# A change to a kernel

A Trainium2 kernel in raw Bass. Each change is traced through the code before it is run; then its result is given, and at the end why.

## The inputs

The reference program's inputs, by name, type and shape:

~~~text
dense_ctx: float32 [1024, 16]
ids: int32 [1024, 32]
tbl_0: float32 [1000, 64]
tbl_1: float32 [125000, 64]
tbl_2: float32 [1000, 64]
tbl_3: float32 [1250, 64]
tbl_4: float32 [1000, 64]
tbl_5: float32 [125000, 64]
tbl_6: float32 [1250, 64]
tbl_7: float32 [1000, 64]
tbl_8: float32 [1250, 64]
tbl_9: float32 [1000, 64]
tbl_10: float32 [12500, 64]
tbl_11: float32 [1000, 64]
tbl_12: float32 [12500, 64]
tbl_13: float32 [1250, 64]
tbl_14: float32 [1250, 64]
tbl_15: float32 [1250, 64]
tbl_16: float32 [12500, 64]
tbl_17: float32 [125000, 64]
tbl_18: float32 [1000, 64]
tbl_19: float32 [1250, 64]
tbl_20: float32 [1000, 64]
tbl_21: float32 [12500, 64]
tbl_22: float32 [1000, 64]
tbl_23: float32 [1000, 64]
tbl_24: float32 [12500, 64]
tbl_25: float32 [1000, 64]
tbl_26: float32 [12500, 64]
tbl_27: float32 [1000, 64]
tbl_28: float32 [1250, 64]
tbl_29: float32 [12500, 64]
tbl_30: float32 [1000, 64]
tbl_31: float32 [1000, 64]
W_top1: float32 [512, 512]
b_top1: float32 [512]
W_top2: float32 [512, 256]
b_top2: float32 [256]
W_top3: float32 [256, 1]
L0_rec_kernel: float32 [64, 496, 64]
~~~

## The kernel

This version passes the check below.

~~~python
import concourse.bass as bass
from concourse import mybir
from contextlib import ExitStack
BATCH, FIELDS, EMBED, CTX = 1024, 32, 64, 16
H1, H2 = 512, 256
P = 128
BT = BATCH // P
HALVES = 2
HB = BATCH // HALVES
FIRST = [0] * (FIELDS + 1)
for _c in range(1, FIELDS):
    FIRST[_c + 1] = FIRST[_c] + (_c + 1) // 2
TILES = FIRST[FIELDS]
BANK_TILES = P // 2
BANKS = TILES // BANK_TILES
GROUP = 4
BANK_GROUPS = BANK_TILES // 4
GROUP = 4
GROUPS = TILES // GROUP
SPARE = [c for c in range(1, FIELDS, 2)]
HT = BT // HALVES
C0 = 24
CHUNK = 8
CHUNKS = TILES // CHUNK
K_SLOTS = -(-FIRST[C0] // CHUNK)
LATE_PAIRS = list(range(C0 // 2, FIELDS // 2))
LATE_BANKS = [b for b in range(BANKS) if (b + 1) * BANK_TILES > FIRST[C0]]
LENT = len(LATE_PAIRS) + len(LATE_BANKS)
OWN_SLOTS = K_SLOTS - LENT
RAW_SLOTS = 4
ROW_SLOTS = 4
MOV_SLOTS = 4
PSUM_SLOTS = 6
PROD_SLOTS = 16
STEPS = ([(c, (0,)) for c in range(1, C0)] + [(c, (1,)) for c in range(1, C0)]
         + [(c, (0, 1)) for c in range(C0, FIELDS)])
LOADS = ([(f, (0,)) for f in range(C0)] + [(f, (1,)) for f in range(C0)]
         + [(f, (0, 1)) for f in range(C0, FIELDS)])
LOAD_OF = [LOADS.index(step) for step in STEPS]
UNITS = []
for _s, (_c, _halves) in enumerate(STEPS):
    _parts = [(n, h) for n in range(FIRST[_c], FIRST[_c + 1]) for h in _halves]
    UNITS += [(_s, _parts[i:i + 2]) for i in range(0, len(_parts), 2)]
UNIT_OF = {part: u for u, (_, parts) in enumerate(UNITS) for part in parts}
FIRST_UNIT = [next(u for u, (s, _) in enumerate(UNITS) if s == step) for step in range(len(STEPS))] + [len(UNITS)]
CHUNK_FIRST = [min(UNIT_OF[part] for part in UNIT_OF if part[0] // CHUNK == k) for k in range(CHUNKS)]
CHUNK_LAST = [max(UNIT_OF[part] for part in UNIT_OF if part[0] // CHUNK == k) for k in range(CHUNKS)]
def ring(uses, size):
    at, taken, owner, place = {}, {}, [None] * size, 0
    for name, width in uses:
        place = -(-place // width) * width % size
        at[name] = place
        taken[name] = sorted({n for n in owner[place:place + width] if n is not None})
        owner[place:place + width] = [name] * width
        place = (place + width) % size
    return at, taken
PAIR_OF = [s if c == 1 or c % 2 == 0 else s - 1 for s, (c, _) in enumerate(STEPS)]
MOV_AT, MOV_TAKES = ring([(s, len(halves)) for s, (_, halves) in enumerate(STEPS)], MOV_SLOTS)
ROW_AT, ROW_TAKES = ring([(n // 2, len(LOADS[n][1])) for n in range(0, len(LOADS), 2)], ROW_SLOTS)
PROD_AT, PROD_TAKES = ring([(u, len(parts)) for u, (_, parts) in enumerate(UNITS)], PROD_SLOTS)
def plan():
    after = [[] for _ in range(len(UNITS) + 8)]
    def put(u, *step):
        after[max(u, 0)].append(step)
    pair_at = field_at = lo_at = copy_at = 0
    for s, (c, halves) in enumerate(STEPS):
        first = FIRST_UNIT[s]
        free = max([FIRST_UNIT[n + 1] + 1 for n in MOV_TAKES[s]], default=0)
        waits_for_gather = c <= PACED[halves[0]]
        pair_lead, lo_lead, field_lead, copy_lead = (0, 0, 0, 0) if waits_for_gather else LEAD[0 if c < 8 else len(halves)]
        if PAIR_OF[s] == s:
            pair_at = max(first - pair_lead, pair_at)
            put(pair_at, "pair", s)
            lo_at = max(first - lo_lead, pair_at, copy_at)
            put(lo_at, "lo", s)
        field_at = max(first - field_lead, min(free, first), field_at, pair_at)
        copy_at = max(first - copy_lead, field_at, lo_at)
        put(field_at, "field", s)
        put(copy_at, "copy", s)
    for k in range(CHUNKS):
        at = CHUNK_FIRST[k] - CHUNK_LEAD[k >= K_SLOTS]
        if k >= K_SLOTS:
            at = max(at, CHUNK_LAST[k - OWN_SLOTS] + 2)
        put(at, "round", k)
        put(at + 1 if at > 0 else 0, "finish", k)
    for g in range(GROUPS):
        for h in range(HALVES):
            u = UNIT_OF[GROUP * g + GROUP - 1, h]
            both = len(STEPS[UNITS[u][0]][1]) == 2
            u += SUM_LAG[both][h]
            put(min(u, len(UNITS)), "sum", g, h)
            if g % BANK_GROUPS == BANK_GROUPS - 1:
                put(min(u, len(UNITS)), "read", g // BANK_GROUPS, h)
    order = []
    for u in range(len(after)):
        order += after[u]
        if u < len(UNITS):
            order.append(("tile", u))
    return order
PACED = (4, 0)
SUM_LAG = {False: (3, 3), True: (3, 5)}
LEAD = {0: (9, 8, 7, 7), 1: (5, 4, 4, 3), 2: (9, 8, 7, 6)}
CHUNK_LEAD = (10, 20)
ORDER = plan()
NUMBER = {}
for _step in ORDER:
    NUMBER[_step] = sum(1 for k in NUMBER if k[0] == _step[0]) + 1
PSUM_USES = [step for step in ORDER if step[0] in ("tile", "pair")]
PSUM_AT, PSUM_TAKES = ring([(step, len(UNITS[step[1]][1] if step[0] == "tile" else STEPS[step[1]][1]))
                            for step in PSUM_USES], PSUM_SLOTS)
CTX_TILES = [FIRST[c + 1] - 1 for c in SPARE]
assert [k[1] for k in ORDER if k[0] == "field"] == list(range(len(STEPS)))
assert [k[1] for k in ORDER if k[0] == "finish"] == list(range(CHUNKS))
def rows_count(load):
    return 16 * HT * sum(len(LOADS[n][1]) for n in range(load % (2 * ROW_SLOTS), load + 1, 2 * ROW_SLOTS))
def own(c):
    return slice(64 * (c % 2), 64 * (c % 2) + 64)
def spans(halves):
    return slice(halves[0] * HB, (halves[-1] + 1) * HB)
def build(nc, ids, tables, kmat, ctx_t, w1, b1, w2, b2, w3, out):
    f32, f32r, i32 = mybir.dt.float32, mybir.dt.float32r, mybir.dt.int32
    ALU, ACT = mybir.AluOpType, mybir.ActivationFunctionType
    ctx = ExitStack()
    with ctx:
        def sb(name, shape, dt=f32):
            return ctx.enter_context(nc.sbuf_tensor(name, shape, dt))
        def sem(name):
            return ctx.enter_context(nc.semaphore(name))
        with nc.sbuf_tensor("k_lent", [P, LENT, CHUNK * P], f32r) as k_lent:
            pass
        late_pairs = sb("late_pairs", [P, len(LATE_PAIRS), BATCH])
        late_z = sb("late_z", [P, len(LATE_BANKS), BATCH])
        idx = sb("idx", [P, BT * FIELDS], i32)
        rows = sb("rows", [P, ROW_SLOTS * HT, 2, EMBED])
        k_raw = sb("k_raw", [P, RAW_SLOTS, CHUNK * P])
        pair_lo = sb("pair_lo", [P, BATCH])
        k_own = sb("k_own", [P, OWN_SLOTS, CHUNK * P], f32r)
        mov_hi = sb("mov_hi", [P, MOV_SLOTS * HB], f32r)
        mov_lo = sb("mov_lo", [P, MOV_SLOTS * HB], f32r)
        early_pairs = sb("early_pairs", [P, LATE_PAIRS[0], BATCH])
        prod = sb("prod", [P, PROD_SLOTS * HB])
        early_z = sb("early_z", [P, LATE_BANKS[0], BATCH])
        ident = sb("ident", [P, P])
        pick = sb("pick", [P, 62])
        w3_sb = sb("w3_sb", [P, H2 // P])
        b1_sb = sb("b1_sb", [P, H1 // P])
        b2_sb = sb("b2_sb", [P, H2 // P])
        w1_sb = k_raw[:, :, :].rearrange("p s c -> p (s c)")[:, 0:BANKS * H1].rearrange("p (k f) -> p k f", f=H1)
        w2_sb = rows[:, :, :, :].rearrange("p t f j -> p (t f j)")[:, 0:H1 // P * H2].rearrange(
            "p (k f) -> p k f", f=H2)
        layers = prod[:, :].rearrange("p (k b) -> p k b", b=BATCH)
        h1 = layers[:, 0:H1 // P, :]
        h2 = layers[:, H1 // P:(H1 + H2) // P, :]
        y_sb = layers[0:1, (H1 + H2) // P, :]
        psum = ctx.enter_context(nc.psum_tensor("psum", [P, 8, HB], f32))
        z_ps = psum[:, PSUM_SLOTS:PSUM_SLOTS + HALVES, :]
        def k_slot(k):
            return k_lent[:, k, :] if k < LENT else k_own[:, (k - LENT) % OWN_SLOTS, :]
        def pair(k, halves):
            place = early_pairs[:, k, :] if k < LATE_PAIRS[0] else late_pairs[:, k - LATE_PAIRS[0], :]
            return place[:, spans(halves)]
        def z_bank(bank, half):
            place = early_z[:, bank, :] if bank < LATE_BANKS[0] else late_z[:, bank - LATE_BANKS[0], :]
            return place[:, spans((half,))]
        def slot(step, width):
            return psum[:, PSUM_AT[step]:PSUM_AT[step] + width // HB, :].rearrange("p h b -> p (h b)")
        idx_loaded = sem("idx_loaded")
        rows_loaded = [sem(f"rows_loaded{s}") for s in range(2 * ROW_SLOTS)]
        raw_loaded = [sem(f"raw_loaded{s}") for s in range(RAW_SLOTS)]
        small_loaded = sem("small_loaded")
        w1_loaded = sem("w1_loaded")
        w2_loaded = sem("w2_loaded")
        ctx_loaded = sem("ctx_loaded")
        last_ctx_loaded = sem("last_ctx_loaded")
        ident_blank = sem("ident_blank")
        pick_blank = sem("pick_blank")
        consts_set = sem("consts_set")
        k_hi_done = sem("k_hi_done")
        k_lo_done = sem("k_lo_done")
        pair_turned = sem("pair_turned")
        pair_done = sem("pair_done")
        pair_hi_done = sem("pair_hi_done")
        pair_lo_done = sem("pair_lo_done")
        mov_hi_done = sem("mov_hi_done")
        mov_lo_done = sem("mov_lo_done")
        tile_done = sem("tile_done")
        prod_done = sem("prod_done")
        summed = sem("summed")
        z_done = sem("z_done")
        h1_ps_done = sem("h1_ps_done")
        h1_done = sem("h1_done")
        h2_ps_done = sem("h2_ps_done")
        h2_done = sem("h2_done")
        y_ps_done = sem("y_ps_done")
        y_done = sem("y_done")
        stored = sem("stored")
        block = ctx.enter_context(nc.Block())
        @block.sync
        def _(sp):
            def load_chunk(k):
                for half in (slice(0, 64), slice(64, 128)):
                    sp.dma_start(k_raw[half, k % RAW_SLOTS, :],
                                 kmat[:, k * CHUNK * P:(k + 1) * CHUNK * P]).then_inc(raw_loaded[k % RAW_SLOTS], 16)
            sp.dma_start(idx[:, :], ids).then_inc(idx_loaded, 16)
            for k in range(RAW_SLOTS):
                load_chunk(k)
            for dst, src in ((w3_sb[:, :], w3), (b1_sb[:, :], b1), (b2_sb[:, :], b2)):
                sp.dma_start(dst, src).then_inc(small_loaded, 16)
            for step in ORDER:
                if step[0] == "finish" and step[1] + RAW_SLOTS < CHUNKS:
                    sp.wait_ge(k_lo_done, step[1] + 1)
                    load_chunk(step[1] + RAW_SLOTS)
                if step[0] == "read":
                    bank, h = step[1:]
                    sp.wait_ge(z_done, NUMBER[step])
                    for n, tile in enumerate(CTX_TILES):
                        if tile // BANK_TILES == bank:
                            row = 32 * (tile % GROUP) + 2 * (tile % BANK_TILES // GROUP) + 1
                            sp.dma_start(z_bank(bank, h)[row:row + 1, :], ctx_t[n:n + 1, spans((h,))]).then_inc(
                                last_ctx_loaded if bank == BANKS - 1 else ctx_loaded, 16)
                if step == ("finish", CHUNKS - 1):
                    sp.wait_ge(k_lo_done, CHUNKS)
                    sp.dma_start(w1_sb, w1.rearrange("(k p) f -> p k f", p=P)).then_inc(w1_loaded, 16)
                if step == ("pair", PAIR_OF[-1]):
                    sp.wait_ge(pair_turned, NUMBER[step])
                    sp.dma_start(w2_sb, w2.rearrange("(k p) f -> p k f", p=P)).then_inc(w2_loaded, 16)
            sp.wait_ge(y_done, HALVES)
            sp.dma_start(out.rearrange("b one -> one b"), y_sb).then_inc(stored, 16)
            sp.wait_ge(stored, 16)
        @block.gpsimd
        def _(pool):
            def gather(load):
                f, halves = LOADS[load]
                for old in ROW_TAKES[load // 2]:
                    pool.wait_ge(pair_turned, old + 1)
                for n, t in enumerate(range(halves[0] * HT, (halves[-1] + 1) * HT)):
                    nc.gpsimd.indirect_dma_start(
                        out=rows[:, ROW_AT[load // 2] * HT + n, load % 2, :], out_offset=None, in_=tables[f],
                        in_offset=bass.IndirectOffsetOnAxis(ap=idx[:, f * BT + t:f * BT + t + 1], axis=0),
                    ).then_inc(rows_loaded[load % (2 * ROW_SLOTS)], 16)
            pool.wait_ge(idx_loaded, 16)
            gather(0)
            gather(1)
            nc.gpsimd.memset(ident[:, :], 0.0).then_inc(ident_blank, 1)
            pool.wait_ge(ident_blank, 1)
            nc.gpsimd.affine_select(out=ident[:, :], in_=ident[:, :], compare_op=ALU.not_equal, fill=1.0, base=0,
                                    pattern=[[-1, P]], channel_multiplier=1).then_inc(consts_set, 1)
            for load in range(2, len(LOADS)):
                gather(load)
        @block.tensor
        def _(pe):
            def wait_slot(step):
                for old in PSUM_TAKES[step]:
                    pe.wait_ge(prod_done if old[0] == "tile" else pair_done, NUMBER[old])
            def transpose_pair(step):
                load, halves = LOAD_OF[step[1]] // 2 * 2, STEPS[step[1]][1]
                for n in (load, load + 1):
                    pe.wait_ge(rows_loaded[n % (2 * ROW_SLOTS)], rows_count(n))
                wait_slot(step)
                width = HB * len(halves)
                for n in range(HT * len(halves)):
                    two_fields = rows[:, ROW_AT[load // 2] * HT + n, :, :].rearrange("p f j -> p (f j)")
                    last = nc.tensor.transpose(slot(step, width)[:, n * P:(n + 1) * P], two_fields, ident[:, :])
                last.then_inc(pair_turned, 1)
            def make_tile(step):
                u = step[1]
                s, parts = UNITS[u]
                if u == FIRST_UNIT[s]:
                    pe.wait_ge(mov_hi_done, 2 * (s + 1))
                    pe.wait_ge(mov_lo_done, 2 * (s + 1))
                for k in sorted({tile // CHUNK for tile, _ in parts}):
                    if u == CHUNK_FIRST[k]:
                        pe.wait_ge(k_lo_done, k + 1)
                wait_slot(step)
                for n, (tile, h) in enumerate(parts):
                    k_tile = k_slot(tile // CHUNK)[:, tile % CHUNK * P:(tile % CHUNK + 1) * P]
                    bank = psum[:, PSUM_AT[step] + n, :]
                    field = MOV_AT[s] + STEPS[s][1].index(h)
                    b = slice(field * HB, (field + 1) * HB)
                    nc.tensor.matmul(bank, k_tile, mov_hi[:, b], start=True, stop=False)
                    last = nc.tensor.matmul(bank, k_tile, mov_lo[:, b], start=False, stop=True)
                last.then_inc(tile_done, 1)
            def sum_group(step):
                group, h = step[1:]
                t = group % BANK_GROUPS
                if t == 0 and group:
                    pe.wait_ge(z_done, NUMBER["read", group // BANK_GROUPS - 1, h])
                pe.wait_ge(prod_done, UNIT_OF[GROUP * group + GROUP - 1, h] + 1)
                for g in range(GROUP):
                    part = (GROUP * group + g, h)
                    place = PROD_AT[UNIT_OF[part]] + UNITS[UNIT_OF[part]][1].index(part)
                    last = nc.tensor.matmul(z_ps[32 * g:32 * g + 32, h, :], pick[:, 30 - 2 * t:62 - 2 * t],
                                            prod[:, place * HB:(place + 1) * HB],
                                            start=t == 0, stop=t == BANK_GROUPS - 1)
                last.then_inc(summed, 1)
            pe.wait_ge(consts_set, 3)
            for step in ORDER:
                if step[0] == "pair":
                    transpose_pair(step)
                if step[0] == "tile":
                    make_tile(step)
                if step[0] == "sum":
                    sum_group(step)
            def layer1(half, m, k):
                return nc.tensor.matmul(psum[:, 4 * half + m, :], w1_sb[:, k, m * P:(m + 1) * P],
                                        z_bank(k, half), start=k == 0, stop=k == BANKS - 1)
            pe.wait_ge(w1_loaded, 16)
            pe.wait_ge(prod_done, len(UNITS))
            pe.wait_ge(ctx_loaded, 16 * HALVES * sum(t // BANK_TILES < BANKS - 1 for t in CTX_TILES))
            for m in range(H1 // P):
                for k in range(BANKS - 1):
                    layer1(0, m, k)
            pe.wait_ge(last_ctx_loaded, 16 * HALVES * sum(t // BANK_TILES == BANKS - 1 for t in CTX_TILES))
            for m in range(H1 // P):
                layer1(0, m, BANKS - 1).then_inc(h1_ps_done, 1)
            for m in range(H1 // P):
                for k in range(BANKS):
                    last = layer1(1, m, k)
                last.then_inc(h1_ps_done, 1)
            pe.wait_ge(w2_loaded, 16)
            pe.wait_ge(small_loaded, 3 * 16)
            for half in range(HALVES):
                pe.wait_ge(h1_done, H1 // P * (half + 1))
                for m in range(H2 // P):
                    for k in range(H1 // P):
                        last = nc.tensor.matmul(psum[:, 4 * half + m, :], w2_sb[:, k, m * P:(m + 1) * P],
                                                h1[:, k, spans((half,))], start=k == 0, stop=k == H1 // P - 1)
                    last.then_inc(h2_ps_done, 1)
            pe.wait_ge(h2_done, HALVES * H2 // P)
            for k in range(H2 // P):
                for half in range(HALVES):
                    last = nc.tensor.matmul(psum[32 * half:32 * half + 1, 4 * half + 2, :], w3_sb[:, k:k + 1],
                                            h2[:, k, spans((half,))], start=k == 0, stop=k == H2 // P - 1)
                    if k == H2 // P - 1:
                        last.then_inc(y_ps_done, 1)
        @block.scalar
        def _(act):
            def round_chunk(k):
                act.wait_ge(raw_loaded[k % RAW_SLOTS], 32 * (k // RAW_SLOTS + 1))
                if k >= K_SLOTS:
                    act.wait_ge(tile_done, CHUNK_LAST[k - OWN_SLOTS] + 1)
                nc.scalar.copy(k_slot(k), k_raw[:, k % RAW_SLOTS, :]).then_inc(k_hi_done, 1)
            def keep_pair(step):
                c, halves = STEPS[step[1]]
                act.wait_ge(pair_turned, NUMBER[step])
                if c // 2 in LATE_PAIRS:
                    act.wait_ge(tile_done, CHUNK_LAST[LATE_PAIRS.index(c // 2)] + 1)
                nc.scalar.copy(pair(c // 2, halves), slot(step, HB * len(halves))).then_inc(pair_done, 1)
            def round_pair(s):
                c, halves = STEPS[s]
                act.wait_ge(pair_done, NUMBER["pair", s])
                if s:
                    act.wait_ge(mov_lo_done, 2 * s)
                nc.scalar.copy(pair_lo[:, 0:HB * len(halves)].bitcast(f32r),
                               pair(c // 2, halves)).then_inc(pair_hi_done, 1)
            def round_field(s):
                c, halves = STEPS[s]
                act.wait_ge(pair_done, NUMBER["pair", PAIR_OF[s]])
                if MOV_TAKES[s]:
                    act.wait_ge(tile_done, FIRST_UNIT[MOV_TAKES[s][-1] + 1])
                b = slice(MOV_AT[s] * HB, MOV_AT[s] * HB + HB * len(halves))
                for half in (slice(0, 64), slice(64, 128)):
                    nc.scalar.copy(mov_hi[half, b], pair(c // 2, halves)[own(c), :]).then_inc(mov_hi_done, 1)
            def copy_lo(s):
                c, halves = STEPS[s]
                act.wait_ge(pair_lo_done, NUMBER["pair", PAIR_OF[s]])
                width = HB * len(halves)
                b = slice(MOV_AT[s] * HB, MOV_AT[s] * HB + width)
                for half in (slice(0, 64), slice(64, 128)):
                    nc.scalar.copy(mov_lo[half, b], pair_lo[own(c), 0:width]).then_inc(mov_lo_done, 1)
            def read_bank(step):
                bank, h = step[1:]
                act.wait_ge(summed, NUMBER["sum", BANK_GROUPS * (bank + 1) - 1, h])
                nc.scalar.copy(z_bank(bank, h), z_ps[:, h, :]).then_inc(z_done, 1)
            for step in ORDER:
                if step[0] == "round":
                    round_chunk(step[1])
                if step[0] == "pair":
                    keep_pair(step)
                if step[0] == "lo":
                    round_pair(step[1])
                if step[0] == "field":
                    round_field(step[1])
                if step[0] == "copy":
                    copy_lo(step[1])
                if step[0] == "read":
                    read_bank(step)
            act.wait_ge(small_loaded, 3 * 16)
            for half in range(HALVES):
                for m in range(H1 // P):
                    act.wait_ge(h1_ps_done, H1 // P * half + m + 1)
                    nc.scalar.activation(h1[:, m, spans((half,))], psum[:, 4 * half + m, :], ACT.Relu,
                                         bias=b1_sb[:, m:m + 1]).then_inc(h1_done, 1)
            for half in range(HALVES):
                for m in range(H2 // P):
                    act.wait_ge(h2_ps_done, H2 // P * half + m + 1)
                    nc.scalar.activation(h2[:, m, spans((half,))], psum[:, 4 * half + m, :], ACT.Relu,
                                         bias=b2_sb[:, m:m + 1]).then_inc(h2_done, 1)
            for half in range(HALVES):
                act.wait_ge(y_ps_done, half + 1)
                nc.scalar.copy(y_sb[:, spans((half,))], psum[32 * half:32 * half + 1, 4 * half + 2, :]).then_inc(y_done, 1)
        @block.vector
        def _(dve):
            def finish_chunk(k):
                dve.wait_ge(k_hi_done, k + 1)
                lo = k_slot(k)[64:128, :]
                nc.vector.tensor_tensor(lo, k_raw[64:128, k % RAW_SLOTS, :], lo.bitcast(f32),
                                        ALU.subtract).then_inc(k_lo_done, 1)
            def finish_pair(s):
                c, halves = STEPS[s]
                dve.wait_ge(pair_hi_done, NUMBER["pair", s])
                lo = pair_lo[:, 0:HB * len(halves)]
                nc.vector.tensor_tensor(lo, pair(c // 2, halves), lo,
                                        ALU.subtract).then_inc(pair_lo_done, 1)
            def multiply(step):
                u = step[1]
                s, parts = UNITS[u]
                c, halves = STEPS[s]
                dve.wait_ge(tile_done, u + 1)
                if u == FIRST_UNIT[s]:
                    dve.wait_ge(pair_done, NUMBER["pair", PAIR_OF[s]])
                if PROD_TAKES[u]:
                    dve.wait_ge(summed, max(NUMBER["sum", tile // GROUP, h]
                                            for old in PROD_TAKES[u] for tile, h in UNITS[old][1]))
                width = HB * len(parts)
                dst = prod[:, PROD_AT[u] * HB:PROD_AT[u] * HB + width]
                src = slot(step, width)
                r = parts[0][0] - FIRST[c]
                if len(halves) == 2:
                    nc.vector.tensor_tensor(dst, src, pair(r, halves), ALU.mult).then_inc(prod_done, 1)
                else:
                    fields = early_pairs[:, r:r + len(parts), spans(halves)]
                    nc.vector.tensor_tensor(dst.rearrange("p (n b) -> p n b", b=HB), src.rearrange("p (n b) -> p n b", b=HB),
                                            fields, ALU.mult).then_inc(prod_done, 1)
            nc.vector.memset(pick[:, :], 0.0).then_inc(pick_blank, 1)
            dve.wait_ge(pick_blank, 1)
            nc.vector.memset(pick[0:64, 30:31], 1.0).then_inc(consts_set, 1)
            nc.vector.memset(pick[64:128, 31:32], 1.0).then_inc(consts_set, 1)
            for step in ORDER:
                if step[0] == "finish":
                    finish_chunk(step[1])
                if step[0] == "lo":
                    finish_pair(step[1])
                if step[0] == "tile":
                    multiply(step)
def kernel(ids, dense_ctx, W_top1, b_top1, W_top2, b_top2, W_top3, L0_rec_kernel, **tables):
    import numpy as np
    import concourse.bacc as bacc
    from concourse.bass_utils import run_bass_kernel_spmd
    slots, spare = [], []
    for c in range(1, FIELDS):
        for r in range(c + c % 2):
            if r < c:
                slots.append(r * FIELDS - r * (r + 1) // 2 + c - r - 1)
            else:
                spare.append(len(slots))
                slots.append(-1)
    kept = np.array([s for s, p in enumerate(slots) if p >= 0])
    pair = np.array([p for p in slots if p >= 0])
    K = np.asarray(L0_rec_kernel)
    kmat = np.zeros((EMBED, len(slots), EMBED), K.dtype)
    kmat[:, kept] = K[:, pair]
    tile = np.arange(len(slots)) // 2
    place = P * (tile // BANK_TILES) + 32 * (tile % GROUP) + 2 * (tile % BANK_TILES // GROUP) + np.arange(len(slots)) % 2
    W1 = np.asarray(W_top1)
    w1 = np.zeros_like(W1)
    w1[place[kept]] = W1[pair]
    w1[place[np.array(spare)]] = W1[len(pair):]
    arrays = {
        "ids": np.ascontiguousarray(np.asarray(ids).reshape(BT, P, FIELDS).transpose(1, 2, 0).reshape(P, FIELDS * BT)),
        "kmat": kmat.reshape(EMBED, -1),
        "ctx_t": np.ascontiguousarray(np.asarray(dense_ctx).T),
        "w1": w1,
        "b1": np.ascontiguousarray(np.asarray(b_top1).reshape(-1, P).T),
        "w2": np.ascontiguousarray(np.asarray(W_top2)),
        "b2": np.ascontiguousarray(np.asarray(b_top2).reshape(-1, P).T),
        "w3": np.ascontiguousarray(np.asarray(W_top3).reshape(-1, P).T),
    }
    for f in range(FIELDS):
        arrays[f"tbl_{f}"] = np.ascontiguousarray(np.asarray(tables[f"tbl_{f}"]))
    nc = bacc.Bacc("TRN2", target_bir_lowering=False, num_devices=1)
    ap = {name: nc.dram_tensor(f"{name}_dram", a.shape, mybir.dt.from_np(a.dtype), kind="ExternalInput").ap()
          for name, a in arrays.items()}
    out = nc.dram_tensor("y_dram", (BATCH, 1), mybir.dt.float32, kind="ExternalOutput").ap()
    build(nc, ap["ids"], [ap[f"tbl_{f}"] for f in range(FIELDS)], ap["kmat"], ap["ctx_t"],
          ap["w1"], ap["b1"], ap["w2"], ap["b2"], ap["w3"], out)
    result = run_bass_kernel_spmd(nc, [{f"{name}_dram": a for name, a in arrays.items()}], core_ids=[0])
    return result.results[0]["y_dram"]
~~~

## The check

Each version is built for the chip and then run in the instruction-level simulator with its race detector on. The run must end, and the outputs must be finite and agree with the reference within bounds. A version can fail by a data race, a semaphore race, a deadlock, NaN or inf, wrong values, a read of memory that it has not written, or a refusal by the build. The simulator fills memory that was never written with NaN and refuses most reads of bytes that still belong to an earlier tile.

## Change 1, to the kernel above

~~~diff
--- before.py
+++ after.py
@@ -32,10 +32,13 @@
 MOV_SLOTS = 4
 PSUM_SLOTS = 6
 PROD_SLOTS = 16
-STEPS = ([(c, (0,)) for c in range(1, C0)] + [(c, (1,)) for c in range(1, C0)]
-         + [(c, (0, 1)) for c in range(C0, FIELDS)])
-LOADS = ([(f, (0,)) for f in range(C0)] + [(f, (1,)) for f in range(C0)]
-         + [(f, (0, 1)) for f in range(C0, FIELDS)])
+BLENDED = 2
+BLEND_AT = 10
+FIELD_PAIRS = [(k, (0,)) for k in range(BLEND_AT)] + [(k, (1,)) for k in range(BLENDED)]
+FIELD_PAIRS += [(k, (0,)) for k in range(BLEND_AT, C0 // 2)]
+FIELD_PAIRS += [(k, (1,)) for k in range(BLENDED, C0 // 2)] + [(k, (0, 1)) for k in range(C0 // 2, FIELDS // 2)]
+STEPS = [(c, halves) for k, halves in FIELD_PAIRS for c in (2 * k, 2 * k + 1) if c]
+LOADS = [(f, halves) for k, halves in FIELD_PAIRS for f in (2 * k, 2 * k + 1)]
 LOAD_OF = [LOADS.index(step) for step in STEPS]
 UNITS = []
 for _s, (_c, _halves) in enumerate(STEPS):
~~~

### Trace

1. The diff has one hunk.
   - `STEPS` and `LOADS` are now derived from `FIELD_PAIRS`: pairs 0-9 half 0, pairs 0-1 half 1, pairs 10-11 half 0, pairs 2-11 half 1, pairs 12-15 both halves.
   - `BLENDED` and `BLEND_AT` are new names.
   - Tensor sizes, instructions and semaphores are untouched. `UNITS`, `ORDER`, `NUMBER`, the rings and all wait values are recomputed.

2. Do gathers still match transposes? There are 28 pairs, 24 of width 1 and then 4 of width 2, the same width sequence as before, so `ROW_AT` and `rows_count` keep their values. Step 19 is (1,(1,)). `LOADS.index` gives 21, `load` becomes 20, which is field 0 half 1, and `ROW_AT[10]` holds it. Its pair number is 11, as `old + 1` in `gather` expects. `if c` drops only field 0, and `PAIR_OF` finds each odd c directly after its even partner. Closed by `range(load % (2 * ROW_SLOTS), load + 1, 2 * ROW_SLOTS)`.

3. First units by hand: c=1..4 half 0 at 0,1,2,3; c=17 at 40, c=18 at 45, c=19 at 50. Then c=1,2,3 half 1 at 55,56,57; c=20 to 23 half 0 at 58,63,69,75; c=4 half 1 at 81, c=5 at 82, c=6 at 84, c=7 at 86, c=8 at 88.

4. Can the larger leads for c < 8 put a step before something it needs? With (pair, lo, field, copy) positions:
   - s=18: field 46, copy 47.
   - s=19: 46, 47, 48, 48.
   - s=20: 47, 48, 49, 49.
   - s=21: field 51 (slot of s=17 free at 51), copy 51.
   - s=22: 53, 54, 56, 56, since s=18 frees at 56.
   - s=26: 72, 73, 74, 74.
   - s=29: field 82, before its first unit 86.
   - s=30: 83, 84, 84, 85.

   Every field and copy precedes its first tile, and the field positions never fall, so the order assertion holds. `lo_at` includes `copy_at`, so `pair_lo` is overwritten only after the copies counted by `mov_lo_done, 2 * s`.

5. Is a `mov_hi` slot rewritten under a live matmul? s=22 takes s=18 and waits `tile_done` at `FIRST_UNIT[19]`=55, meaning units 0-54, all of c=19. The skill's TensorE page states that matmuls complete in program order, so this count is sufficient. `mov_lo` is written later on the same engine, after that wait.

6. Does the product read a pair that is absent? Half 1 c=3 reads pairs 0 and 1 half 1, pair numbers 11 and 12. c=20 half 0 reads up to pair 9 and waits for pair 10 half 0, number 13; c=22 waits 14. `pair_done` counts in-order ScalarE copies, so an earlier pair is included. The last early step, c=23 half 1, likewise has pairs 0-11 of its half. Closed by `dve.wait_ge(pair_done, NUMBER["pair", PAIR_OF[s]])`.

7. Could a four-tile group be split by the blend and hold `prod` slots for long? `FIRST[20]`=100 and `FIRST[4]`=4 are both multiples of 4. Half 0 stops at a full group 24; half 1 stops at full group 0. Group 0 half 1 ends at unit 57, summed at position 60; its 55-57 slots return about eight units later, from 63. Thus `summed` is supplied earlier in `ORDER`.

8. Do the two accumulations collide? `z_ps` half 0 is bank 6, half 1 bank 7. Group 0 half 1 starts bank 7 while bank 6 is mid-chain. A `first_mm` clears only its own bank and the written quadrants, by the skill's PSUM page, so half 0 keeps its partial sums. Each half's groups still run in tile order, and reuse waits on `NUMBER["read", group // BANK_GROUPS - 1, h]`. The read numbers follow the new interleaving on both sides.

9. Chunks: first use remains half 0 and last use half 1. Chunk 12 starts at unit 53; chunk 13 (tile 104) at 60, round at 50, finish at 51. Chunk 18 replaces chunk 6 at `CHUNK_LAST[6] + 2` or later. Late pairs still wait for chunks 0-3's half 1 tiles. `late_z` is first written after tile 191, beyond chunks 4 and 5. The lent storage stays ordered.

10. PSUM ring: slots are recomputed from actual `ORDER`; each reuse waits on `prod_done` or `pair_done`. A prior tile's multiply precedes the taker in order, and no wait found points forward, so no cycle appears. Bank-sized slots keep engines off one bank.

11. Nothing remains open. The riskiest access is s=22's rewrite of the c=19 moving slot across the blend, closed by `act.wait_ge(tile_done, FIRST_UNIT[MOV_TAKES[s][-1] + 1])`; group alignment protects the product ring. The forecast is a pass.

Verdict before the run: it passes the check (chance of passing: 92 in 100).

### Result

The version passed the check.

## Why change 1 passed

A near version deadlocked:

~~~text
DeadlockException: Deadlock detected!
simulate(): machine quiescent with 26 timeline(s) still parked — deadlock:
  Core 0: DVE waits for PE, PE waits for DVE.
  Core 0: DVE is stuck at I-4276 (TensorTensor, kernel.py:436): summed (Sem131) is 23 and must be >= 26. PE I-1557 (Matmult, kernel.py:295) would add 1, but comes 3 instructions after I-1554, where PE is stuck; 104 more instructions would add t
~~~

From that version to this one:

~~~diff
--- before.py
+++ after.py
@@ -33,8 +33,8 @@
 PSUM_SLOTS = 6
 PROD_SLOTS = 16
-BLENDED = 3
-FIELD_PAIRS = [(k, (0,)) for k in range(C0 // 2 - BLENDED)]
-for _k in range(BLENDED):
-    FIELD_PAIRS += [(_k, (1,)), (C0 // 2 - BLENDED + _k, (0,))]
+BLENDED = 2
+BLEND_AT = 10
+FIELD_PAIRS = [(k, (0,)) for k in range(BLEND_AT)] + [(k, (1,)) for k in range(BLENDED)]
+FIELD_PAIRS += [(k, (0,)) for k in range(BLEND_AT, C0 // 2)]
 FIELD_PAIRS += [(k, (1,)) for k in range(BLENDED, C0 // 2)] + [(k, (0, 1)) for k in range(C0 // 2, FIELDS // 2)]
 STEPS = [(c, halves) for k, halves in FIELD_PAIRS for c in (2 * k, 2 * k + 1) if c]
~~~

The place most easily broken is the product ring. `multiply` overwrites a `prod` slot only after `summed` covers the old product's group, and `sum_group` needs all four tiles of that group. The rule comes from the code: a group left open on one half must not outlast the `PROD_SLOTS = 16` ring.

Here `BLENDED = 2` and `BLEND_AT = 10` put both cuts on group ends: half 0 stops at 100 tiles (groups 0 to 24), half 1 at 4 (group 0). Half 1's group 0 is made in units 55 to 57 and placed for summing at 60 as sum 26. Its slots are first reused by unit 64, so the wait can be met.

The near version ran nine pairs of half 0 (81 tiles), then pair 0 of half 1 (tile 0 alone, unit 45), then pair 9 of half 0 (19 tiles, more than 16 slots). Unit 53 there reuses the slots of units 44 and 45, so it needs sum 26, group 0 of half 1, whose tiles 1 to 3 come later. The message says exactly that: `summed` is 23 and must be at least 26. The 23 are groups 0 to 22. PE, stuck 3 instructions before the incrementing matmul, is likely at group 23's `prod_done` wait, which needs unit 53.

On a chip. No chip run of this version is shown, and a pass in the simulator leaves that open.

The trace in hindsight. The forecast was right. Step 7 decided it: whole groups on both sides of the blend, so the sum precedes the reuse.

One detail in step 7 is false: "about eight units later, from 63". Unit 55 has an even place; units 55 to 57 fill 4 slots, 58 to 62 fill 10, and 63 the last 2. Reuse starts at unit 64, still after the sum at position 60.

Step 11 named the moving slot as riskiest and the product ring only second, while the near version's message points to the ring. The first units, lead positions, chunk numbers and pair numbers of the other steps recount correctly. The pass settles, for the simulator, step 10's general claim that no cycle appears.

To carry over. When a change reorders the steps that feed a fixed product ring, check for each half that every cut falls on a whole sum group, or that the slots used before the group closes fit the ring.
